# A change to a kernel

A Trainium2 kernel in raw Bass. Each change is traced through the code before it is run; then its result is given, and at the end why.

## The inputs

From the reference program:

~~~python
kernel_name = 'mk_pixart_seq_d1_seqx_r2_67aa4b'
~~~

The reference program's inputs, by name, type and shape:

~~~text
x: float32 [16, 1024, 512]
ctx_1024: float32 [16, 64, 512]
cond_1024: float32 [16, 512]
L0_xcond_Wq: float32 [512, 512]
L0_xcond_bq: float32 [512]
L0_xcond_Wkv: float32 [512, 1024]
L0_xcond_bkv: float32 [1024]
L0_xcond_Wp: float32 [512, 512]
L0_xcond_bp: float32 [512]
L0_xcond_Wss_q: float32 [512, 1024]
L0_xcond_bss_q: float32 [1024]
L0_xcond_Wss_kv: float32 [512, 1024]
L0_xcond_bss_kv: float32 [1024]
~~~

## The kernel

This version passes the check below. Parts that the changes do not touch are left out, as marked.

~~~python
from contextlib import ExitStack
import concourse.bass as bass
from concourse import mybir
ALU = mybir.AluOpType
ACT = mybir.ActivationFunctionType
F32 = mybir.dt.float32
F32R = mybir.dt.float32r
F16 = mybir.dt.float16
U32 = mybir.dt.uint32
AX_X = mybir.AxisListType.X
ABSMAX = bass.bass_isa.ReduceOp.absmax
P = 128
EPS = 1e-5
EXPONENT_BITS = 0x7F800000
V_TOP = 2.0 ** 14
def adaln_cross_attention(nc, x, ctx_in, cond, Wq, bq, Wkv, bkv, Wp, bp, Wss_q, bss_q, Wss_kv, bss_kv, out):
    B, LQ, H = x.shape
    LKV = ctx_in.shape[1]
    DH = 32
    NH = H // DH
    KC = H // P
    PER = LQ // P
    TILE = 4
    UNITS = B * PER
    PAIRS = NH // 2
    HPG = P // DH
    VC = DH + 1
    CT = B * LKV // P
    HALF = NH // 2
    BH = 8
    assert P == 2 * LKV and H == 512 and PER == 2 * TILE and NH == KC * HPG
    with ExitStack() as ctx:
        def sb(name, shape, dt, stack=ctx):
            return stack.enter_context(nc.sbuf_tensor(name, shape, dt))
        def psum(name, shape):
            return ctx.enter_context(nc.psum_tensor(name, shape, F32))
        def sem(name):
            return ctx.enter_context(nc.semaphore(name))
        ps_s = psum("ps_s", [P, 2, 512])
# ... lines 40 to 42 left out
        ps_v = psum("ps_v", [P, 2, 512])
        ident = sb("ident", [P, P], F32)
        wq = sb("wq", [P, KC, H], F32)
# ... lines 46 to 51 left out
        cx = k_all[:].rearrange("p b k l -> p (b k l)").rearrange("p (t d) -> p t d", t=CT)
        kb_hi = sb("kb_hi", [P, KC, HPG, LKV], F32R)
        kb_lo = sb("kb_lo", [P, KC, HPG, LKV], F32R)
        v_all = sb("v_all", [P, 2, B, PAIRS, DH], F16)
# ... lines 56 to 86 left out
        BSSQ, BSSKV, BQ, BK, BV = 0, 2 * KC, 4 * KC, 5 * KC, 6 * KC
        row_slots = pr[:].rearrange("p h l -> p (h l)").rearrange("p (s n) -> p s n", s=2)
        o_slot = o[:].rearrange("p h d -> p (h d)")
        brow = o_slot[0:7 * KC, 0:P]
        c_row = row_slots[0:B, 0, :]
        turned = [row_slots[:, 0, :], row_slots[:, 1, :], o_slot]
        v16 = [t[:].rearrange("p g n -> p (g n)").rearrange("p (s n) -> p s n", s=2) for t in (pt_hi, pt_lo)]
        bv_cols = o_slot.rearrange("p (k n) -> p k n", k=KC)
        bias_t = sb("bias_t", [P, 7 * KC], F32)
        c_t = sb("c_t", [P, KC, B], F32)
        silu_t = sb("silu_t", [P, KC, B], F32)
# ... lines 98 to 106 left out
            raw = sb("raw", [P, 8, KC * H], F32, scratch)
        xT_hi = sb("xT_hi", [P, 2, KC, 512], F32R)
        xT_lo = sb("xT_lo", [P, 2, KC, 512], F32R)
# ... lines 110 to 112 left out
        wk_raw = raw[:, 0, :].rearrange("p (k n) -> p k n", k=KC)
        wv_raw = raw[:, 2, :].rearrange("p (k n) -> p k n", k=KC)
        wss = [raw[:, 4 + 2 * a:6 + 2 * a, :].rearrange("p a n -> p (a n)").rearrange("p (k n) -> p k n", k=KC)
               for a in range(2)]
        mod_rows = [raw[0:B, 1 + 2 * a, 0:2 * H] for a in range(2)]
        wv_hi, wv_lo = xT_hi[:, 1], xT_lo[:, 1]
        wk_hi, wk_lo = wp_hi[:, :, :], wp_lo[:, :, :]
        cT_hi = [q_hi[:, 1], q_lo[:, 1]]
        cT_lo = [cT_rest[:, 0], cT_rest[:, 1]]
        wp_raw = xr[:, :, :]
        ld_small, ld_ctx, ld_ss, ld_ssq, ld_kv, ld_wq, ld_wp, ld_bp = (
            sem(n) for n in ("ld_small", "ld_ctx", "ld_ss", "ld_ssq", "ld_kv", "ld_wq", "ld_wp", "ld_bp"))
        id_zero, id_ready, zeros_ready, consts_ready, bd_ready = (
            sem(n) for n in ("id_zero", "id_ready", "zeros_ready", "consts_ready", "bd_ready"))
        small_turned, c_copied, c_exp, silu_step, mod_mm, mod_copied, mod_turned, mod_ready = (
            sem(n) for n in ("small_turned", "c_copied", "c_exp", "silu_step", "mod_mm", "mod_copied", "mod_turned",
                             "mod_ready"))
        bq_mm, bq_ready = sem("bq_mm"), sem("bq_ready")
        c_stats, c_mv, c_pool, cx_ready, cx_turned, c_mul, c_mod, cT_hi_done, cT_done = (
            sem(n) for n in ("c_stats", "c_mv", "c_pool", "cx_ready", "cx_turned", "c_mul", "c_mod", "cT_hi_done",
                             "cT_done"))
        wv_hi_done, wv_done, wk_hi_done, wk_done = (
            sem(n) for n in ("wv_hi_done", "wv_done", "wk_hi_done", "wk_done"))
        k_mm, k_ready, v_mm, v_copied, v_max, v_red, v_step, v_scaled, v_hi_done, v_lo_done, v_placed = (
            sem(n) for n in ("k_mm", "k_ready", "v_mm", "v_copied", "v_max", "v_red", "v_step", "v_scaled",
                             "v_hi_done", "v_lo_done", "v_placed"))
        wp_hi_done, wp_ready, bv_spread, bv_mm, bias_ready = (
            sem(n) for n in ("wp_hi_done", "wp_ready", "bv_spread", "bv_mm", "bias_ready"))
        x_loaded = [sem(f"x_loaded{i}") for i in range(4)]
# ... lines 142 to 159 left out
        def wait(eng, s, n):
            if not isinstance(n, int) or n > 0:
                eng.wait_ge(s, n)
        def unit(b, off):
            return PER * b + off
        def exists(b, off):
            return not isinstance(b, int) or 0 <= PER * b + off < UNITS
# ... lines 167 to 171 left out
        def every_step(eng, step, prime=None):
            if prime:
                prime()
            for i in range(PER):
                step(0, i)
            with eng.Fori(1, B - 1) as b:
                for i in range(PER):
                    step(b, i)
            for i in range(PER):
                step(B - 1, i)
            for i in range(4):
                step(B, i)
        block = ctx.enter_context(nc.Block())
        @block.sync
        def _(sp):
            sp.dma_start(c_row, cond).then_inc(ld_small, 16)
            for at, v, n in ((BSSQ, bss_q, 2 * KC), (BSSKV, bss_kv, 2 * KC), (BQ, bq, KC), (BK, bkv, 2 * KC)):
                sp.dma_start(brow[at:at + n, :], v.rearrange("(r c) -> r c", c=P)).then_inc(ld_small, 16)
            for w, v, s in ((wss[0], Wss_kv, ld_ss), (None, ctx_in, ld_ctx), (wss[1], Wss_q, ld_ssq), (wq[:, :, :], Wq, ld_wq)):
                if w is None:
                    sp.dma_start(cx, v.rearrange("b l d -> (b l) d").rearrange("(t p) d -> p t d", p=P)).then_inc(s, 16)
                else:
                    sp.dma_start(w, v.rearrange("(k p) n -> p k n", p=P)).then_inc(s, 16)
            for w, at in ((wv_raw, H), (wk_raw, 0)):
                sp.dma_start(w, Wkv[:, at:at + H].rearrange("(k p) n -> p k n", p=P)).then_inc(ld_kv, 16)
            sp.dma_start(bp_row[:, :], bp.rearrange("(a n) -> a n", a=1).partition_broadcast(P)).then_inc(ld_bp, 16)
            def load_x(b, off):
                if not exists(b, off):
                    return
                wait(sp, xh_ready, unit(b, off - 3))
                sp.dma_start(x_in[:, off % 4, :], x_units[unit(b, off)]).then_inc(x_loaded[off % 4], 16)
            def load_xr(b, off):
                if not exists(b, off):
                    return
                wait(sp, stored[off % 4], 16 * (2 * b + off // 4))
                sp.dma_start(xr[:, off % 4, :], x_units[unit(b, off)]).then_inc(xr_loaded[off % 4], 16)
            def step(b, i):
                load_x(b, i + 12)
                load_xr(b, i)
            for f in range(4):
                load_x(0, f)
            sp.dma_start(wp_raw, Wp.rearrange("(k p) n -> p k n", p=P)).then_inc(ld_wp, 16)
            for f in range(4, 12):
                load_x(0, f)
            sp.wait_ge(wp_ready, 1)
            sp.wait_ge(bv_mm, 1)
            for i in range(PER):
                step(0, i)
            with sp.Fori(1, B - 2) as b:
                for i in range(PER):
                    step(b, i)
            for b in (B - 2, B - 1):
                for i in range(PER):
                    step(b, i)
        @block.gpsimd
        def _(pool):
# ... lines 228 to 239 left out
            for par in range(2):
                rows = slice(LKV * par, LKV * (par + 1))
                pool.memset(vb[rows, 0, :, par, DH:VC], 1.0).then_inc(bd_ready, 1)
                pool.wait_ge(bd_ready, 3 + par)
            pool.wait_ge(c_mv, CT)
            pool.tensor_scalar(cveps[:, :], cmv[:, :, 1], EPS, 1.0, ALU.add, ALU.mult).then_inc(c_pool, 1)
            pool.wait_ge(c_pool, 1)
            pool.wait_ge(consts_ready, 4)
            pool.tensor_tensor(crstd[:, :], cveps[:, :], half_neg[:, :], ALU.pow).then_inc(c_pool, 1)
            def context_lo(n):
                m, half = n // 2, n % 2
                pool.wait_ge(cT_hi_done, n + 1)
                pool.tensor_tensor(cT_lo[half][:, m, :], turned[n % 3], cT_hi[half][:, m, :].bitcast(F32),
                                   ALU.subtract).then_inc(cT_done, 1)
            def value_scale(t):
                pool.wait_ge(v_max, t + 1)
                pool.partition_all_reduce(v_scale[:, t, :], v_inv[:, t, :], P,
                                          bass.bass_isa.ReduceOp.max).then_inc(v_red, 1)
                pool.wait_ge(v_step, 3 * (t + 1))
                rows = row_slots[:, t % 2, :].rearrange("p (h d) -> p h d", d=DH)
                pool.tensor_tensor(rows, rows, v_inv[:, t, :].unsqueeze(2).to_broadcast([P, NH, DH]), ALU.mult)\
                    .then_inc(v_scaled, 1)
            def moments(b, off):
                if not exists(b, off):
                    return
                s = off % 2
                wait(pool, xh_ready, unit(b, off - 1))
                wait(pool, ln_mv, upto(b, off))
                pool.tensor_tensor(nmv[:, s, :], mv[:, s, :], sign[:, :], ALU.mult).then_inc(ln_step, 1)
                wait(pool, ln_step, 3 * unit(b, off) + 1)
                pool.tensor_tensor(veps[:, s:s + 1], nmv[:, s, 1:2], eps[:, :], ALU.add).then_inc(ln_step, 1)
                wait(pool, ln_step, 3 * unit(b, off) + 2)
                pool.tensor_tensor(rstd[:, s:s + 1], veps[:, s:s + 1], half_neg[:, 0:1], ALU.pow)\
                    .then_inc(ln_step, 1)
            def await_moments(b, off):
                if exists(b, off):
                    wait(pool, xT_turned, unit(b, off - 1))
                    wait(pool, ln_step, 3 * upto(b, off))
            def normalise(b, off):
                if exists(b, off):
                    s = off % 2
                    pool.tensor_scalar(xh[:, s, :], x_in[:, off % 4, :], nmv[:, s, 0:1], rstd[:, s:s + 1],
                                       ALU.add, ALU.mult).then_inc(xh_ready, 1)
# ... lines 283 to 288 left out
            def scaled_wq(b, m):
                if not batch_exists(b):
                    return
                if m == 0:
                    wait(pool, w_tmp_done, KC * b)
                    pool.tensor_copy(cur_sc[:, :], one_sc[:, b, :]).then_inc(sc_staged, 1)
                    wait(pool, sc_staged, b + 1)
                wait(pool, w_done, KC * b + m)
                pool.tensor_tensor(w_tmp[:, :, :], wq[:, :, m * P:(m + 1) * P],
                                   cur_sc[:, :].unsqueeze(2).to_broadcast([P, KC, P]), ALU.mult)\
                    .then_inc(w_tmp_done, 1)
            def keys_lo(b):
                if not batch_exists(b):
                    return
                for r in range(HPG):
                    rows = slice(DH * r, DH * (r + 1))
                    wait(pool, kb_hi_done, HPG * b + r + 1)
                    pool.tensor_tensor(kb_lo[rows, :, r, :], k_all[rows, b, :, :], kb_hi[rows, :, r, :].bitcast(F32),
                                       ALU.subtract).then_inc(kb_done, 1)
                    wait(pool, kb_done, HPG * b + r + 1)
            def step(b, i):
                moments(b, i + 8)
                await_moments(b, i + 8)
                residual(b, i - 3)
                normalise(b, i + 8)
                if 1 <= i <= 4:
                    scaled_wq(b + 1, i - 1)
                if i == 7:
                    keys_lo(b + 1)
            def prime():
                for n in range(2 * KC):
                    context_lo(n)
                pool.wait_ge(mod_ready, 4)
                pool.wait_ge(ld_wq, 16)
                for m in range(KC):
                    scaled_wq(0, m)
                def layernorm(f):
                    moments(0, f)
                    await_moments(0, f)
                    normalise(0, f)
                layernorm(0)
                layernorm(1)
                for t in range(CT):
                    value_scale(t)
                for n in range(6):
                    layernorm(n + 2)
                    if n == 4:
                        keys_lo(0)
            every_step(pool, step, prime)
        @block.scalar
        def _(act):
            act.wait_ge(c_copied, 1)
            act.activation(sig_t[:, :, :], c_t[:, :, :], ACT.Exp, scale=-1.0).then_inc(c_exp, 1)
            for side in range(2):
                act.wait_ge(mod_mm, side + 1)
                banks = (ps_s, ps_v)[side]
                act.copy(mod_rows[side].rearrange("b (a n) -> b a n", a=2), banks[0:B, :, :]).then_inc(mod_copied, 1)
            for n in range(2 * KC):
                act.wait_ge(c_mod, n + 1)
                act.copy(cT_hi[n % 2][:, n // 2, :], turned[n % 3]).then_inc(cT_hi_done, 1)
            def turned_x(b, off):
                if not exists(b, off):
                    return
                s = (off // 4) % 2
                cols = slice(P * (off % 4), P * (off % 4 + 1))
                wait(act, xT_turned, upto(b, off))
                if off % 4 == 0:
                    wait(act, q_mm, unit(b, off - 4))
                act.copy(xT_hi[:, s, :, cols], ps_t[:, 0, :].rearrange("p (k n) -> p k n", k=KC))\
                   .then_inc(xT_hi_done, 1)
# ... lines 359 to 364 left out
            def keys_hi(b):
                if not batch_exists(b):
                    return
                wait(act, s_mm, 2 * PER * b)
                for r in range(HPG):
                    rows = slice(DH * r, DH * (r + 1))
                    act.copy(kb_hi[rows, :, r, :], k_all[rows, b, :, :]).then_inc(kb_hi_done, 1)
# ... lines 372 to 379 left out
            def query_bias(b):
                if not batch_exists(b):
                    return
                wait(act, q_done, PER * b)
                act.copy(cur_bq[:, :], bqT[:, b, :]).then_inc(bq_staged, 1)
                wait(act, bq_staged, b + 1)
# ... lines 386 to 393 left out
            def query(b, off):
                if not exists(b, off):
                    return
                s, m = (off // 4) % 2, off % 4
                wait(act, q_mm, upto(b, off))
                if m == 0:
                    wait(act, s_mm, 2 * unit(b, off - 4))
                act.activation(q_hi[:, s, m, :], ps_q[:, :], ACT.Identity, bias=cur_bq[:, m:m + 1])\
                   .then_inc(q_hi_done, 1)
            def scaled_wq_hi(b, m):
                if not batch_exists(b):
                    return
                wait(act, w_tmp_done, KC * b + m + 1)
                wait(act, q_mm, PER * (b - 1) + 4 + m + 1)
                act.copy(w_hi[:, :, m * P:(m + 1) * P], w_tmp[:, :, :]).then_inc(w_hi_done, 1)
            def step(b, i):
                turned_x(b, i + 7)
                turned_o(b, i - 3)
                if i == 1:
                    values(b)
                if i == 4:
                    query_bias(b + 1)
                if i == 7:
                    keys_hi(b + 1)
                turned_p(b, i - 1, 0)
                turned_p(b, i - 1, 1)
                query(b, i + 4)
                if exists(b, i):
                    wait(act, sub_done, 2 * upto(b, i))
                    act.activation(pr[:, :, :], pr[:, :, :], ACT.Exp).then_inc(exp_done, 1)
                if isinstance(b, int) and b == 0 and i == 0:
                    split_wp()
                if 1 <= i <= 4:
                    scaled_wq_hi(b + 1, i - 1)
                if exists(b, i - 4):
                    s = (i - 4) % 4
                    wait(act, y_ready, upto(b, i - 4))
                    act.dma_start(out_units[unit(b, i - 4)], xr[:, s, :]).then_inc(stored[s], 16)
            def split_wp():
                act.wait_ge(k_mm, 2 * KC)
                act.wait_ge(ld_wp, 16)
                act.copy(wp_hi[:, :, :], wp_raw).then_inc(wp_hi_done, 1)
            def prime():
                act.wait_ge(ld_kv, 32)
                act.copy(wv_hi, wv_raw).then_inc(wv_hi_done, 1)
                for m in range(KC):
                    scaled_wq_hi(0, m)
                act.copy(wk_hi, wk_raw).then_inc(wk_hi_done, 1)
                act.wait_ge(bq_ready, 1)
                query_bias(0)
                for t in range(CT + 1):
                    if t < CT:
                        act.wait_ge(v_mm, t + 1)
                        wait(act, v_lo_done, t - 1)
                        act.copy(row_slots[:, t % 2, :], ps_s[:, t % 2, :]).then_inc(v_copied, 1)
                    if t > 0:
                        act.wait_ge(v_scaled, t)
                        wait(act, v_placed, t - 2)
                        act.copy(v16[0][:, (t - 1) % 2, :], row_slots[:, (t - 1) % 2, :]).then_inc(v_hi_done, 1)
                act.wait_ge(wk_done, 1)
                for n in range(4):
                    turned_x(0, n)
                for n in range(4, 8):
                    query(0, n - 4)
                    if n == 4:
                        act.wait_ge(k_ready, KC)
                        act.wait_ge(bd_ready, 4)
                        keys_hi(0)
                    if n < 7:
                        turned_x(0, n)
            every_step(act, step, prime)
            for s in stored:
                act.wait_ge(s, 16 * (UNITS // 4))
        @block.vector
        def _(dve):
# ... lines 469 to 471 left out
            dve.wait_ge(c_exp, 1)
            dve.tensor_scalar(sig_t[:, :, :], sig_t[:, :, :], 1.0, None, ALU.add).then_inc(silu_step, 1)
            dve.wait_ge(silu_step, 1)
            dve.reciprocal(sig_t[:, :, :], sig_t[:, :, :]).then_inc(silu_step, 1)
# ... lines 476 to 484 left out
            def modulation(side):
                at, outs = ((BSSKV, (sc_kv[:, :, :], sh_kv[:, :, :])),
                            (BSSQ, (one_sc[:].rearrange("p b k -> p k b"), sh_q[:, :, :])))[side]
                dve.wait_ge(mod_turned, side + 1)
                ps = ps_t[:, side, 0:2 * KC * B].rearrange("p (m b) -> p m b", b=B)
                for part, (o_ap, plus) in enumerate(zip(outs, (1.0, 0.0))):
                    bias = bias_t[:, at + KC * part:at + KC * (part + 1)].unsqueeze(2).to_broadcast([P, KC, B])
                    dve.scalar_tensor_tensor(out=o_ap, in0=ps[:, KC * part:KC * (part + 1), :], scalar=plus,
                                             in1=bias, op0=ALU.add, op1=ALU.add).then_inc(mod_ready, 1)
            modulation(0)
            dve.wait_ge(c_pool, 2)
            for t in range(CT):
                dve.tensor_scalar(cx[:, t, :], cx[:, t, :], cmv[:, t, 0:1], crstd[:, t:t + 1],
                                  ALU.subtract, ALU.mult).then_inc(cx_ready, 1)
            modulation(1)
            for n in range(2 * KC):
                k, half = n // 2, n % 2
                seg = turned[n % 3].rearrange("p (b l) -> p b l", b=BH)
                sc = sc_kv[:, k, BH * half:BH * (half + 1)].unsqueeze(2).to_broadcast([P, BH, LKV])
                sh = sh_kv[:, k, BH * half:BH * (half + 1)].unsqueeze(2).to_broadcast([P, BH, LKV])
                if n == 0:
                    dve.wait_ge(mod_ready, 2)
                dve.wait_ge(cx_turned, n + 1)
                wait(dve, cT_done, n - 2)
                dve.tensor_tensor(seg, ps_t[:, n % 2, :].rearrange("p (b l) -> p b l", b=BH), sc, ALU.mult)\
                   .then_inc(c_mul, 1)
                dve.wait_ge(c_mul, n + 1)
                dve.tensor_tensor(seg, seg, sh, ALU.add).then_inc(c_mod, 1)
            dve.wait_ge(bq_mm, 1)
            dve.tensor_tensor(bqT[:].rearrange("p b m -> p m b"),
                              ps_q[:, 0:KC * B].rearrange("p (m b) -> p m b", b=B),
                              bias_t[:, BQ:BQ + KC].unsqueeze(2).to_broadcast([P, KC, B]), ALU.add)\
               .then_inc(bq_ready, 1)
            def keys(n):
                half, m = n // KC, n % KC
                dve.wait_ge(k_mm, n + 1)
                dve.tensor_scalar(k_all[:, BH * half:BH * (half + 1), m, :],
                                  ps_v[:, n % 2, :].rearrange("p (b l) -> p b l", b=BH),
                                  bias_t[:, BK + m:BK + m + 1], DH ** -0.5, ALU.add, ALU.mult).then_inc(k_ready, 1)
            def value_max(t):
                dve.wait_ge(v_copied, t + 1)
                dve.tensor_reduce(v_inv[:, t, :], row_slots[:, t % 2, :].rearrange("p (h d) -> p h d", d=DH),
                                  AX_X, ALU.max, apply_absolute_value=True).then_inc(v_max, 1)
            def value_power(t):
                dve.wait_ge(v_red, t + 1)
                dve.tensor_scalar(v_scale[:, t, :], v_scale[:, t, :], 1e-30, 1.0 / V_TOP, ALU.max, ALU.mult)\
                   .then_inc(v_step, 1)
                dve.wait_ge(v_step, 3 * t + 1)
                dve.tensor_scalar(v_scale[:, t, :].bitcast(U32), v_scale[:, t, :].bitcast(U32), EXPONENT_BITS, None,
                                  ALU.bitwise_and).then_inc(v_step, 1)
                dve.wait_ge(v_step, 3 * t + 2)
                dve.reciprocal(v_inv[:, t, :], v_scale[:, t, :]).then_inc(v_step, 1)
            def value_place(t):
                s = t % 2
                dve.wait_ge(v_hi_done, t + 1)
                dve.tensor_tensor(v16[1][:, s, :], row_slots[:, s, :], v16[0][:, s, :], ALU.subtract)\
                   .then_inc(v_lo_done, 1)
                dve.wait_ge(v_lo_done, t + 1)
                for part in range(2):
                    for hb in range(2):
                        for par in range(2):
                            src = v16[part][LKV * hb:LKV * (hb + 1), s, :]\
                                .rearrange("p (g e d) -> p g e d", e=2, d=DH)[:, :, par, :]
                            last = dve.tensor_copy(v_all[LKV * par:LKV * (par + 1), part, 2 * t + hb, :, :], src)
                last.then_inc(v_placed, 1)
            def stats(b, off):
                if exists(b, off):
                    wait(dve, ln_mv, unit(b, off))
                    wait(dve, x_loaded[off % 4], 16 * (2 * b + off // 4 + 1))
                    dve.bn_stats(st[:, :], x_in[:, off % 4, :]).then_inc(ln_bn, 1)
            def await_stats(b, off):
                if exists(b, off):
                    wait(dve, xh_ready, unit(b, off - 1))
                    wait(dve, ln_bn, upto(b, off))
            def mean_var(b, off):
                if exists(b, off):
                    dve.bn_aggr(mv[:, off % 2, :], st[:, :]).then_inc(ln_mv, 1)
            def turned_x(b, off):
                if not exists(b, off):
                    return
                s = (off // 4) % 2
                cols = slice(P * (off % 4), P * (off % 4 + 1))
                wait(dve, xT_hi_done, upto(b, off))
                dve.tensor_tensor(xT_lo[:, s, :, cols], ps_t[:, 0, :].rearrange("p (k n) -> p k n", k=KC),
                                  xT_hi[:, s, :, cols].bitcast(F32), ALU.subtract).then_inc(xT_done, 1)
# ... lines 570 to 622 left out
            def query(b, off):
                if not exists(b, off):
                    return
                s, m = (off // 4) % 2, off % 4
                wait(dve, q_hi_done, upto(b, off))
                dve.scalar_tensor_tensor(out=q_lo[:, s, m, :], in0=ps_q[:, :], scalar=cur_bq[:, m:m + 1],
                                         in1=q_hi[:, s, m, :].bitcast(F32), op0=ALU.add, op1=ALU.subtract)\
                   .then_inc(q_done, 1)
            def scaled_wq_lo(b, m):
                if not batch_exists(b):
                    return
                wait(dve, w_hi_done, KC * b + m + 1)
                cols = slice(P * m, P * (m + 1))
                dve.tensor_tensor(w_lo[:, :, cols], w_tmp[:, :, :], w_hi[:, :, cols].bitcast(F32), ALU.subtract)\
                   .then_inc(w_done, 1)
            def step(b, i):
                stats(b, i + 8)
                await_stats(b, i + 8)
                turned_x(b, i + 7)
                mean_var(b, i + 8)
                turned_o(b, i - 3)
                if i == 2 and batch_exists(b):
                    wait(dve, rscale_done, unit(b, 0))
                    dve.tensor_copy(cur_vs[:, :], v_scale_b[:, b, :]).then_inc(vs_staged, 1)
                    wait(dve, vs_staged, b + 1)
                normalise_o(b, i - 2)
                result(b, i - 4)
                softmax_shift(b, i)
                turned_p(b, i - 1, 0)
                turned_p(b, i - 1, 1)
                query(b, i + 4)
                if isinstance(b, int) and b == 0 and i == 0:
                    output_bias()
                    split_wp()
                if 1 <= i <= 4:
                    scaled_wq_lo(b + 1, i - 1)
# ... lines 659 to 662 left out
            def output_bias():
                dve.wait_ge(bv_mm, 1)
                dve.wait_ge(ld_bp, 16)
                dve.tensor_tensor(bp_row[:, :], ps_o[:, :], bp_row[:, :], ALU.add).then_inc(bias_ready, 1)
            def prime():
                def all_stats(f):
                    stats(0, f)
                    await_stats(0, f)
                    mean_var(0, f)
                dve.wait_ge(wv_hi_done, 1)
                dve.tensor_tensor(wv_lo, wv_raw, wv_hi.bitcast(F32), ALU.subtract).then_inc(wv_done, 1)
                for m in range(KC):
                    scaled_wq_lo(0, m)
                dve.wait_ge(wk_hi_done, 1)
                dve.tensor_tensor(wk_lo, wk_raw, wk_hi.bitcast(F32), ALU.subtract).then_inc(wk_done, 1)
                dve.tensor_copy(bv_cols, bias_t[:, BV:BV + KC].unsqueeze(2).to_broadcast([P, KC, P]))\
                   .then_inc(bv_spread, 1)
                all_stats(0)
                all_stats(1)
                for t in range(CT + 1):
                    if t < CT:
                        value_max(t)
                    if t > 0:
                        value_place(t - 1)
                    if t < CT:
                        value_power(t)
                dve.wait_ge(v_step, 3 * CT)
                dve.tensor_copy(v_scale_b[:].rearrange("p (t e) h -> p t e h", e=2),
                                v_scale[:].unsqueeze(2).to_broadcast([P, CT, 2, NH])).then_inc(vs_spread, 1)
                dve.wait_ge(vs_spread, 1)
                for n in range(8):
                    if n < 6:
                        all_stats(n + 2)
                    keys(n)
                    if n >= 4:
                        query(0, n - 4)
                    if n < 7:
                        turned_x(0, n)
            every_step(dve, step, prime)
        @block.tensor
        def _(pe):
            pe.wait_ge(id_ready, 1)
            pe.wait_ge(ld_small, 16 * 5)
            pe.transpose(ps_t[:, 0, 0:7 * KC], brow, ident[0:7 * KC, 0:7 * KC]).then_inc(small_turned, 1)
            for k in range(KC):
                last = pe.transpose(ps_t[:, 1, B * k:B * (k + 1)], c_row[:, P * k:P * (k + 1)], ident[0:B, 0:B])
            last.then_inc(small_turned, 1)
            pe.wait_ge(silu_step, 3)
            for side, landed in enumerate((ld_ss, ld_ssq)):
                banks = (ps_s, ps_v)[side]
                pe.wait_ge(landed, 16)
                for a in range(2):
                    for k in range(KC):
                        last = pe.matmul(banks[0:B, a, :], silu_t[:, k, :], wss[side][:, k, H * a:H * (a + 1)],
                                         start=(k == 0), stop=(k == KC - 1))
                last.then_inc(mod_mm, 1)
                pe.wait_ge(mod_copied, side + 1)
                for m in range(2 * KC):
                    last = pe.transpose(ps_t[:, side, B * m:B * (m + 1)], mod_rows[side][:, P * m:P * (m + 1)],
                                        ident[0:B, 0:B])
                last.then_inc(mod_turned, 1)
            pe.wait_ge(mod_ready, 4)
            for n in range(2 * KC):
                k, half = n // 2, n % 2
                wait(pe, c_mul, n - 1)
                for t in range(4):
                    pe.wait_ge(cx_ready, 4 * half + t + 1)
                    last = pe.transpose(ps_t[:, n % 2, P * t:P * (t + 1)], cx[:, 4 * half + t, P * k:P * (k + 1)],
                                        ident[:, :])
                last.then_inc(cx_turned, 1)
            pe.wait_ge(ld_wq, 16)
            for m in range(KC):
                for k in range(KC):
                    last = pe.matmul(ps_q[:, B * m:B * (m + 1)], wq[:, k, P * m:P * (m + 1)], sh_q[:, k, :],
                                     start=(k == 0), stop=(k == KC - 1))
            last.then_inc(bq_mm, 1)
            def split_product(dst, terms):
                last = None
                for n, (a, b) in enumerate((terms(p, k) for p in ((0, 0), (0, 1), (1, 0)) for k in range(KC))):
                    last = pe.matmul(dst, a, b, start=(n == 0), stop=(n == 3 * KC - 1))
                return last
            def value_rows(t):
                wait(pe, v_copied, t - 1)
                half, cols = t // 4, slice(P * (t % 4), P * (t % 4 + 1))
                split_product(ps_s[:, t % 2, :], lambda p, k: (
                    (cT_hi, cT_lo)[p[0]][half][:, k, cols], (wv_hi, wv_lo)[p[1]][:, k, :])).then_inc(v_mm, 1)
            def key_rows(n):
                half, m = n // KC, n % KC
                wait(pe, k_ready, n - 1)
                split_product(ps_v[:, n % 2, :], lambda p, k: (
                    (wk_hi, wk_lo)[p[0]][:, k, P * m:P * (m + 1)],
                    (cT_hi, cT_lo)[p[1]][half][:, k, :])).then_inc(k_mm, 1)
            def bias_product():
                pe.wait_ge(bv_spread, 1)
                pe.wait_ge(ld_wp, 16)
                for k in range(KC):
                    last = pe.matmul(ps_o[:, :], bv_cols[:, k, :], wp_raw[:, k, :], start=(k == 0), stop=(k == KC - 1))
                last.then_inc(bv_mm, 1)
            def turn_x(b, off):
                if not exists(b, off):
                    return
                wait(pe, xh_ready, upto(b, off))
                wait(pe, xT_done, unit(b, off))
                wait(pe, pt_done, 2 * unit(b, off - 9) + 1)
                for k in range(KC):
                    last = pe.transpose(ps_t[:, 0, P * k:P * (k + 1)], xh[:, off % 2, P * k:P * (k + 1)], ident[:, :])
                last.then_inc(xT_turned, 1)
            def project(b, off):
                if not exists(b, off):
                    return
                s, m = (off // 4) % 2, off % 4
                if m == 0:
                    wait(pe, xT_done, upto(b, off + 3))
                if off % PER < 4:
                    wait(pe, w_done, KC * (b + off // PER) + m + 1)
                wait(pe, q_done, unit(b, off))
                cols = slice(P * m, P * (m + 1))
                n = 0
                for w, xt in ((w_hi, xT_hi), (w_hi, xT_lo), (w_lo, xT_hi)):
                    for k in range(KC):
                        last = pe.matmul(ps_q[:, :], w[:, k, cols], xt[:, s, k, :], start=(n == 0),
                                         stop=(n == 3 * KC - 1))
                        n += 1
                last.then_inc(q_mm, 1)
# ... lines 787 to 859 left out
            def step(b, i):
                score(b, i)
                turn_p(b, i - 1)
                project(b, i + 4)
                project_out(b, i - 3)
                turn_x(b, i + 8)
                turn_o(b, i - 2)
                weigh(b, i - 1)
                if isinstance(b, int) and b == 0 and i == 0:
                    bias_product()
            def prime():
                pe.wait_ge(cT_done, 2 * KC)
                pe.wait_ge(wv_done, 1)
                for t in range(CT):
                    value_rows(t)
                pe.wait_ge(wk_done, 1)
                pe.wait_ge(bq_ready, 1)
                for n in range(2 * KC):
                    key_rows(n)
                    if n >= 4:
                        project(0, n - 4)
                    turn_x(0, n)
            every_step(pe, step, prime)
_INS = ["x", "ctx_1024", "cond_1024", "L0_xcond_Wq", "L0_xcond_bq", "L0_xcond_Wkv", "L0_xcond_bkv", "L0_xcond_Wp",
        "L0_xcond_bp", "L0_xcond_Wss_q", "L0_xcond_bss_q", "L0_xcond_Wss_kv", "L0_xcond_bss_kv"]
_OUTS = [((16, 1024, 512), "float32")]
def kernel(**inputs):
# ... lines 887 to 892 left out
    for name in _INS:
        a = _np.ascontiguousarray(inputs[name])
        arrays[f"in_{name}_dram"] = a
        args.append(nc.dram_tensor(f"in_{name}_dram", a.shape, _mybir.dt.from_np(a.dtype), kind="ExternalInput").ap())
    for i, (shape, dtype) in enumerate(_OUTS):
        dt = _mybir.dt.from_np(_np.dtype(dtype))
        args.append(nc.dram_tensor(f"out_{i}_dram", shape, dt, kind="ExternalOutput").ap())
# ... lines 900 to 903 left out
~~~

## The check

Each version is built for the chip and then run in the instruction-level simulator with its race detector on. The run must end, and the outputs must be finite and agree with the reference within bounds. A version can fail by a data race, a semaphore race, a deadlock, NaN or inf, wrong values, a read of memory that it has not written, or a refusal by the build. The simulator fills memory that was never written with NaN and refuses most reads of bytes that still belong to an earlier tile. The race detector takes semaphore waits and drains, with what follows from them, as order. Queue order serves between TensorE's matmuls and transposes, except in the row-tile case below; on another engine it does not order a compute instruction's write after an earlier compute instruction's read, whatever the distance. It also counts as data races, when nothing orders them, two engines on one PSUM bank and 32-partition quadrant, reads included; two matmuls from different row tiles of one tiling mode into one bank and quadrant; and two Pool instructions in which different Q7 cores both read or both write the same 16 partitions, the cores being counted from each operand's start partition. A wait on an engine's compute instruction covers its earlier compute instructions. Most reads of SBUF or PSUM bytes last written under another tensor's name are refused, padding included.

## Change 1, to the kernel above

~~~diff
--- before.py
+++ after.py
@@ -89,7 +89,6 @@
         o_slot = o[:].rearrange("p h d -> p (h d)")
         brow = o_slot[0:7 * KC, 0:P]
         c_row = row_slots[0:B, 0, :]
-        turned = [row_slots[:, 0, :], row_slots[:, 1, :], o_slot]
         v16 = [t[:].rearrange("p g n -> p (g n)").rearrange("p (s n) -> p s n", s=2) for t in (pt_hi, pt_lo)]
         bv_cols = o_slot.rearrange("p (k n) -> p k n", k=KC)
         bias_t = sb("bias_t", [P, 7 * KC], F32)
@@ -115,13 +114,15 @@
         wss = [raw[:, 4 + 2 * a:6 + 2 * a, :].rearrange("p a n -> p (a n)").rearrange("p (k n) -> p k n", k=KC)
                for a in range(2)]
         mod_rows = [raw[0:B, 1 + 2 * a, 0:2 * H] for a in range(2)]
+        TURNED = 3
+        turned = [raw[:, 4, H * a:H * (a + 1)] for a in range(TURNED)]
         wv_hi, wv_lo = xT_hi[:, 1], xT_lo[:, 1]
         wk_hi, wk_lo = wp_hi[:, :, :], wp_lo[:, :, :]
         cT_hi = [q_hi[:, 1], q_lo[:, 1]]
         cT_lo = [cT_rest[:, 0], cT_rest[:, 1]]
         wp_raw = xr[:, :, :]
-        ld_small, ld_ctx, ld_ss, ld_ssq, ld_kv, ld_wq, ld_wp, ld_bp = (
-            sem(n) for n in ("ld_small", "ld_ctx", "ld_ss", "ld_ssq", "ld_kv", "ld_wq", "ld_wp", "ld_bp"))
+        ld_small, ld_ctx, ld_ss, ld_ssq, ld_wv, ld_wk, ld_wq, ld_wp, ld_bp = (
+            sem(n) for n in ("ld_small", "ld_ctx", "ld_ss", "ld_ssq", "ld_wv", "ld_wk", "ld_wq", "ld_wp", "ld_bp"))
         id_zero, id_ready, zeros_ready, consts_ready, bd_ready = (
             sem(n) for n in ("id_zero", "id_ready", "zeros_ready", "consts_ready", "bd_ready"))
         small_turned, c_copied, c_exp, silu_step, mod_mm, mod_copied, mod_turned, mod_ready = (
@@ -133,9 +134,9 @@
                              "cT_done"))
         wv_hi_done, wv_done, wk_hi_done, wk_done = (
             sem(n) for n in ("wv_hi_done", "wv_done", "wk_hi_done", "wk_done"))
-        k_mm, k_ready, v_mm, v_copied, v_max, v_red, v_step, v_scaled, v_hi_done, v_lo_done, v_placed = (
+        k_mm, k_ready, v_mm, v_copied, v_max, v_red, v_step, v_scaled, v_hi_done, v_lo_done, v_hi_placed, v_placed = (
             sem(n) for n in ("k_mm", "k_ready", "v_mm", "v_copied", "v_max", "v_red", "v_step", "v_scaled",
-                             "v_hi_done", "v_lo_done", "v_placed"))
+                             "v_hi_done", "v_lo_done", "v_hi_placed", "v_placed"))
         wp_hi_done, wp_ready, bv_spread, bv_mm, bias_ready = (
             sem(n) for n in ("wp_hi_done", "wp_ready", "bv_spread", "bv_mm", "bias_ready"))
         x_loaded = [sem(f"x_loaded{i}") for i in range(4)]
@@ -181,19 +182,25 @@
                 step(B - 1, i)
             for i in range(4):
                 step(B, i)
+        def place(copy, part, t):
+            for hb in range(2):
+                for par in range(2):
+                    src = v16[part][LKV * hb:LKV * (hb + 1), t % 2, :]\
+                        .rearrange("p (g e d) -> p g e d", e=2, d=DH)[:, :, par, :]
+                    last = copy(v_all[LKV * par:LKV * (par + 1), part, 2 * t + hb, :, :], src)
+            return last
         block = ctx.enter_context(nc.Block())
         @block.sync
         def _(sp):
             sp.dma_start(c_row, cond).then_inc(ld_small, 16)
             for at, v, n in ((BSSQ, bss_q, 2 * KC), (BSSKV, bss_kv, 2 * KC), (BQ, bq, KC), (BK, bkv, 2 * KC)):
                 sp.dma_start(brow[at:at + n, :], v.rearrange("(r c) -> r c", c=P)).then_inc(ld_small, 16)
-            for w, v, s in ((wss[0], Wss_kv, ld_ss), (None, ctx_in, ld_ctx), (wss[1], Wss_q, ld_ssq), (wq[:, :, :], Wq, ld_wq)):
-                if w is None:
-                    sp.dma_start(cx, v.rearrange("b l d -> (b l) d").rearrange("(t p) d -> p t d", p=P)).then_inc(s, 16)
-                else:
-                    sp.dma_start(w, v.rearrange("(k p) n -> p k n", p=P)).then_inc(s, 16)
-            for w, at in ((wv_raw, H), (wk_raw, 0)):
-                sp.dma_start(w, Wkv[:, at:at + H].rearrange("(k p) n -> p k n", p=P)).then_inc(ld_kv, 16)
+            sp.dma_start(wss[0], Wss_kv.rearrange("(k p) n -> p k n", p=P)).then_inc(ld_ss, 16)
+            sp.dma_start(cx, ctx_in.rearrange("b l d -> (b l) d").rearrange("(t p) d -> p t d", p=P)).then_inc(ld_ctx, 16)
+            sp.dma_start(wss[1], Wss_q.rearrange("(k p) n -> p k n", p=P)).then_inc(ld_ssq, 16)
+            sp.dma_start(wv_raw, Wkv[:, H:2 * H].rearrange("(k p) n -> p k n", p=P)).then_inc(ld_wv, 16)
+            sp.dma_start(wq[:, :, :], Wq.rearrange("(k p) n -> p k n", p=P)).then_inc(ld_wq, 16)
+            sp.dma_start(wk_raw, Wkv[:, 0:H].rearrange("(k p) n -> p k n", p=P)).then_inc(ld_wk, 16)
             sp.dma_start(bp_row[:, :], bp.rearrange("(a n) -> a n", a=1).partition_broadcast(P)).then_inc(ld_bp, 16)
             def load_x(b, off):
                 if not exists(b, off):
@@ -247,9 +254,9 @@
             pool.wait_ge(consts_ready, 4)
             pool.tensor_tensor(crstd[:, :], cveps[:, :], half_neg[:, :], ALU.pow).then_inc(c_pool, 1)
             def context_lo(n):
-                m, half = n // 2, n % 2
+                half, m = n // KC, n % KC
                 pool.wait_ge(cT_hi_done, n + 1)
-                pool.tensor_tensor(cT_lo[half][:, m, :], turned[n % 3], cT_hi[half][:, m, :].bitcast(F32),
+                pool.tensor_tensor(cT_lo[half][:, m, :], turned[n % TURNED], cT_hi[half][:, m, :].bitcast(F32),
                                    ALU.subtract).then_inc(cT_done, 1)
             def value_scale(t):
                 pool.wait_ge(v_max, t + 1)
@@ -320,20 +327,19 @@
                     context_lo(n)
                 pool.wait_ge(mod_ready, 4)
                 pool.wait_ge(ld_wq, 16)
-                for m in range(KC):
-                    scaled_wq(0, m)
                 def layernorm(f):
                     moments(0, f)
                     await_moments(0, f)
                     normalise(0, f)
                 layernorm(0)
-                layernorm(1)
                 for t in range(CT):
                     value_scale(t)
-                for n in range(6):
-                    layernorm(n + 2)
-                    if n == 4:
-                        keys_lo(0)
+                    if t < KC:
+                        scaled_wq(0, t)
+                    if t < 6:
+                        layernorm(t + 1)
+                layernorm(7)
+                keys_lo(0)
             every_step(pool, step, prime)
         @block.scalar
         def _(act):
@@ -343,9 +349,14 @@
                 act.wait_ge(mod_mm, side + 1)
                 banks = (ps_s, ps_v)[side]
                 act.copy(mod_rows[side].rearrange("b (a n) -> b a n", a=2), banks[0:B, :, :]).then_inc(mod_copied, 1)
+            act.wait_ge(ld_wv, 16)
+            act.copy(wv_hi, wv_raw).then_inc(wv_hi_done, 1)
             for n in range(2 * KC):
                 act.wait_ge(c_mod, n + 1)
-                act.copy(cT_hi[n % 2][:, n // 2, :], turned[n % 3]).then_inc(cT_hi_done, 1)
+                act.copy(cT_hi[n // KC][:, n % KC, :], turned[n % TURNED]).then_inc(cT_hi_done, 1)
+                if n == KC - 1:
+                    act.wait_ge(ld_wk, 16)
+                    act.copy(wk_hi, wk_raw).then_inc(wk_hi_done, 1)
             def turned_x(b, off):
                 if not exists(b, off):
                     return
@@ -434,11 +445,6 @@
                 act.wait_ge(ld_wp, 16)
                 act.copy(wp_hi[:, :, :], wp_raw).then_inc(wp_hi_done, 1)
             def prime():
-                act.wait_ge(ld_kv, 32)
-                act.copy(wv_hi, wv_raw).then_inc(wv_hi_done, 1)
-                for m in range(KC):
-                    scaled_wq_hi(0, m)
-                act.copy(wk_hi, wk_raw).then_inc(wk_hi_done, 1)
                 act.wait_ge(bq_ready, 1)
                 query_bias(0)
                 for t in range(CT + 1):
@@ -447,20 +453,27 @@
                         wait(act, v_lo_done, t - 1)
                         act.copy(row_slots[:, t % 2, :], ps_s[:, t % 2, :]).then_inc(v_copied, 1)
                     if t > 0:
-                        act.wait_ge(v_scaled, t)
-                        wait(act, v_placed, t - 2)
-                        act.copy(v16[0][:, (t - 1) % 2, :], row_slots[:, (t - 1) % 2, :]).then_inc(v_hi_done, 1)
-                act.wait_ge(wk_done, 1)
-                for n in range(4):
+                        value_hi(t - 1)
+                    if t < KC:
+                        scaled_wq_hi(0, t)
+                    if t == 1:
+                        act.wait_ge(wk_done, 1)
+                    if 1 <= t <= KC:
+                        turned_x(0, t - 1)
+                    if t > KC:
+                        query(0, t - KC - 1)
+                for n in range(KC, 7):
                     turned_x(0, n)
-                for n in range(4, 8):
-                    query(0, n - 4)
-                    if n == 4:
-                        act.wait_ge(k_ready, KC)
-                        act.wait_ge(bd_ready, 4)
-                        keys_hi(0)
-                    if n < 7:
-                        turned_x(0, n)
+                act.wait_ge(k_ready, KC)
+                act.wait_ge(bd_ready, 4)
+                keys_hi(0)
+            def value_hi(t):
+                act.wait_ge(v_scaled, t + 1)
+                wait(act, v_placed, t - 1)
+                wait(act, v_hi_placed, t - 1)
+                act.copy(v16[0][:, t % 2, :], row_slots[:, t % 2, :]).then_inc(v_hi_done, 1)
+                act.wait_ge(v_hi_done, t + 1)
+                place(act.copy, 0, t).then_inc(v_hi_placed, 1)
             every_step(act, step, prime)
             for s in stored:
                 act.wait_ge(s, 16 * (UNITS // 4))
@@ -496,21 +509,27 @@
             for t in range(CT):
                 dve.tensor_scalar(cx[:, t, :], cx[:, t, :], cmv[:, t, 0:1], crstd[:, t:t + 1],
                                   ALU.subtract, ALU.mult).then_inc(cx_ready, 1)
-            modulation(1)
+            dve.wait_ge(wv_hi_done, 1)
+            dve.tensor_tensor(wv_lo, wv_raw, wv_hi.bitcast(F32), ALU.subtract).then_inc(wv_done, 1)
             for n in range(2 * KC):
-                k, half = n // 2, n % 2
-                seg = turned[n % 3].rearrange("p (b l) -> p b l", b=BH)
+                half, k = n // KC, n % KC
+                seg = turned[n % TURNED].rearrange("p (b l) -> p b l", b=BH)
                 sc = sc_kv[:, k, BH * half:BH * (half + 1)].unsqueeze(2).to_broadcast([P, BH, LKV])
                 sh = sh_kv[:, k, BH * half:BH * (half + 1)].unsqueeze(2).to_broadcast([P, BH, LKV])
                 if n == 0:
                     dve.wait_ge(mod_ready, 2)
                 dve.wait_ge(cx_turned, n + 1)
-                wait(dve, cT_done, n - 2)
+                wait(dve, cT_done, n - TURNED + 1)
                 dve.tensor_tensor(seg, ps_t[:, n % 2, :].rearrange("p (b l) -> p b l", b=BH), sc, ALU.mult)\
                    .then_inc(c_mul, 1)
                 dve.wait_ge(c_mul, n + 1)
                 dve.tensor_tensor(seg, seg, sh, ALU.add).then_inc(c_mod, 1)
-            dve.wait_ge(bq_mm, 1)
+                if n == 0:
+                    modulation(1)
+                if n == KC:
+                    dve.wait_ge(wk_hi_done, 1)
+                    dve.tensor_tensor(wk_lo, wk_raw, wk_hi.bitcast(F32), ALU.subtract).then_inc(wk_done, 1)
+            dve.wait_ge(bq_mm, KC)
             dve.tensor_tensor(bqT[:].rearrange("p b m -> p m b"),
                               ps_q[:, 0:KC * B].rearrange("p (m b) -> p m b", b=B),
                               bias_t[:, BQ:BQ + KC].unsqueeze(2).to_broadcast([P, KC, B]), ALU.add)\
@@ -540,13 +559,7 @@
                 dve.tensor_tensor(v16[1][:, s, :], row_slots[:, s, :], v16[0][:, s, :], ALU.subtract)\
                    .then_inc(v_lo_done, 1)
                 dve.wait_ge(v_lo_done, t + 1)
-                for part in range(2):
-                    for hb in range(2):
-                        for par in range(2):
-                            src = v16[part][LKV * hb:LKV * (hb + 1), s, :]\
-                                .rearrange("p (g e d) -> p g e d", e=2, d=DH)[:, :, par, :]
-                            last = dve.tensor_copy(v_all[LKV * par:LKV * (par + 1), part, 2 * t + hb, :, :], src)
-                last.then_inc(v_placed, 1)
+                place(dve.tensor_copy, 1, t).then_inc(v_placed, 1)
             def stats(b, off):
                 if exists(b, off):
                     wait(dve, ln_mv, unit(b, off))
@@ -669,35 +682,33 @@
                     stats(0, f)
                     await_stats(0, f)
                     mean_var(0, f)
-                dve.wait_ge(wv_hi_done, 1)
-                dve.tensor_tensor(wv_lo, wv_raw, wv_hi.bitcast(F32), ALU.subtract).then_inc(wv_done, 1)
-                for m in range(KC):
-                    scaled_wq_lo(0, m)
-                dve.wait_ge(wk_hi_done, 1)
-                dve.tensor_tensor(wk_lo, wk_raw, wk_hi.bitcast(F32), ALU.subtract).then_inc(wk_done, 1)
                 dve.tensor_copy(bv_cols, bias_t[:, BV:BV + KC].unsqueeze(2).to_broadcast([P, KC, P]))\
                    .then_inc(bv_spread, 1)
                 all_stats(0)
-                all_stats(1)
                 for t in range(CT + 1):
                     if t < CT:
                         value_max(t)
                     if t > 0:
-                        value_place(t - 1)
+                        keys(t - 1)
                     if t < CT:
                         value_power(t)
+                    if t > 0:
+                        value_place(t - 1)
+                    if t < KC:
+                        scaled_wq_lo(0, t)
+                    if t < 6:
+                        all_stats(t + 1)
+                    if 1 <= t <= KC:
+                        turned_x(0, t - 1)
+                    if t > KC:
+                        query(0, t - KC - 1)
                 dve.wait_ge(v_step, 3 * CT)
                 dve.tensor_copy(v_scale_b[:].rearrange("p (t e) h -> p t e h", e=2),
                                 v_scale[:].unsqueeze(2).to_broadcast([P, CT, 2, NH])).then_inc(vs_spread, 1)
                 dve.wait_ge(vs_spread, 1)
-                for n in range(8):
-                    if n < 6:
-                        all_stats(n + 2)
-                    keys(n)
-                    if n >= 4:
-                        query(0, n - 4)
-                    if n < 7:
-                        turned_x(0, n)
+                all_stats(7)
+                for n in range(KC, 7):
+                    turned_x(0, n)
             every_step(dve, step, prime)
         @block.tensor
         def _(pe):
@@ -708,34 +719,44 @@
                 last = pe.transpose(ps_t[:, 1, B * k:B * (k + 1)], c_row[:, P * k:P * (k + 1)], ident[0:B, 0:B])
             last.then_inc(small_turned, 1)
             pe.wait_ge(silu_step, 3)
-            for side, landed in enumerate((ld_ss, ld_ssq)):
-                banks = (ps_s, ps_v)[side]
+            def modulate(side, landed):
                 pe.wait_ge(landed, 16)
                 for a in range(2):
                     for k in range(KC):
-                        last = pe.matmul(banks[0:B, a, :], silu_t[:, k, :], wss[side][:, k, H * a:H * (a + 1)],
-                                         start=(k == 0), stop=(k == KC - 1))
+                        last = pe.matmul((ps_s, ps_v)[side][0:B, a, :], silu_t[:, k, :],
+                                         wss[side][:, k, H * a:H * (a + 1)], start=(k == 0), stop=(k == KC - 1))
                 last.then_inc(mod_mm, 1)
+            def turn_modulation(side):
                 pe.wait_ge(mod_copied, side + 1)
                 for m in range(2 * KC):
                     last = pe.transpose(ps_t[:, side, B * m:B * (m + 1)], mod_rows[side][:, P * m:P * (m + 1)],
                                         ident[0:B, 0:B])
                 last.then_inc(mod_turned, 1)
-            pe.wait_ge(mod_ready, 4)
-            for n in range(2 * KC):
-                k, half = n // 2, n % 2
+            def turn_context(n):
+                half, k = n // KC, n % KC
                 wait(pe, c_mul, n - 1)
                 for t in range(4):
                     pe.wait_ge(cx_ready, 4 * half + t + 1)
                     last = pe.transpose(ps_t[:, n % 2, P * t:P * (t + 1)], cx[:, 4 * half + t, P * k:P * (k + 1)],
                                         ident[:, :])
                 last.then_inc(cx_turned, 1)
-            pe.wait_ge(ld_wq, 16)
-            for m in range(KC):
+            def shift_product(m):
                 for k in range(KC):
                     last = pe.matmul(ps_q[:, B * m:B * (m + 1)], wq[:, k, P * m:P * (m + 1)], sh_q[:, k, :],
                                      start=(k == 0), stop=(k == KC - 1))
-            last.then_inc(bq_mm, 1)
+                last.then_inc(bq_mm, 1)
+            modulate(0, ld_ss)
+            turn_modulation(0)
+            modulate(1, ld_ssq)
+            pe.wait_ge(mod_ready, 2)
+            turn_context(0)
+            turn_modulation(1)
+            pe.wait_ge(mod_ready, 4)
+            pe.wait_ge(ld_wq, 16)
+            for m in range(KC):
+                turn_context(m + 1)
+                shift_product(m)
+            turn_context(5)
             def split_product(dst, terms):
                 last = None
                 for n, (a, b) in enumerate((terms(p, k) for p in ((0, 0), (0, 1), (1, 0)) for k in range(KC))):
@@ -868,16 +889,26 @@
                 if isinstance(b, int) and b == 0 and i == 0:
                     bias_product()
             def prime():
-                pe.wait_ge(cT_done, 2 * KC)
+                pe.wait_ge(cT_done, KC)
                 pe.wait_ge(wv_done, 1)
-                for t in range(CT):
-                    value_rows(t)
+                value_rows(0)
+                turn_context(6)
+                turn_context(7)
                 pe.wait_ge(wk_done, 1)
                 pe.wait_ge(bq_ready, 1)
-                for n in range(2 * KC):
+                key_rows(0)
+                for n in range(1, CT):
+                    if n == KC:
+                        pe.wait_ge(cT_done, 2 * KC)
+                    value_rows(n)
                     key_rows(n)
-                    if n >= 4:
-                        project(0, n - 4)
+                    if n <= KC:
+                        turn_x(0, n - 1)
+                    else:
+                        project(0, n - KC - 1)
+                turn_x(0, KC)
+                project(0, KC - 1)
+                for n in range(KC + 1, 2 * KC):
                     turn_x(0, n)
             every_step(pe, step, prime)
 _INS = ["x", "ctx_1024", "cond_1024", "L0_xcond_Wq", "L0_xcond_bq", "L0_xcond_Wkv", "L0_xcond_bkv", "L0_xcond_Wp",
~~~

### Trace

1. Hunks, in order.
- `turned` leaves `row_slots`/`o_slot` for `raw[:, 4, H*a:H*(a+1)]`, with TURNED = 3.
- `ld_kv` becomes `ld_wv` and `ld_wk`; `v_hi_placed` is new.
- `place` is shared: ACT places part 0 and DVE part 1 of `v_all`.
- SP issues explicit loads in a new order.
- Pool: context order is now (half, m) = (n // KC, n % KC), and `scaled_wq` and layernorms are mixed into the value loop.
- ACT: the `wv_hi` copy follows the modulation copies, `wk_hi` follows n = 3, and the prime is merged.
- DVE: `wv_lo` comes before the context loop, `modulation(1)` after n = 0, `wk_lo` after n = 4, `bq_mm` is awaited at KC, and the prime is merged.
- PE: `modulate(1)` precedes `turn_context(0)`, `turn_modulation(1)` follows it, contexts 6 and 7 move into the prime, and value and key rows alternate.

2. Shapes of the new `turned`. A `raw` row is KC*H = 2048 fp32, 8 KiB; segments end at 1536. Each is [128, 512], legal for DVE, ACT and Pool. Row 4 belongs to `wss[0]`. Does DVE overwrite weights still being read? The first write waits `cx_turned >= 1`, a PE increment after both `modulate` calls. That wait closes it.

3. Rotation of `turned`. n = 3 reuses slot 0 and waits `cT_done >= 1`. Pool's `context_lo(0)` reads slot 0 after `cT_hi_done >= 1`, so ACT's read is covered as well. n = 7 waits for 5, covering n = 4. Closed by `wait(dve, cT_done, n - TURNED + 1)`.

4. PSUM banks of `ps_t`. `modulation(0)` reads bank 0, and PE waits `mod_ready >= 2` before `turn_context(0)` writes there. `turn_modulation(1)` uses bank 1 and `turn_context(1)` follows `mod_ready >= 4`. Context 2 waits `c_mul >= 1`, context 5 waits 4, context 7 waits 6. `turn_x(0, 0)` writes bank 0 after `xh_ready >= 1`, which Pool raises after all eight `context_lo`, hence after the last `c_mul`. No conflict.

5. Is there a cycle? DVE's `wv_lo` needs `wv_hi_done`, which ACT gives after `mod_mm >= 2`; PE gives that before it needs `cx_ready`. DVE at n = 1 needs `cx_turned` 2, and PE needs `mod_ready` 4 first, raised by DVE after n = 0. At n = 4 DVE waits for `wk_hi_done`, given after `c_mod` 4. PE's prime waits `cT_done >= 4`, reachable with contexts 0 to 5 turned; 6 and 7 then follow. No cycle.

6. Value loop. At t = 0 PE runs `value_rows(0)`; ACT copies, and DVE runs max, then `value_power(0)` after Pool's reduce. At t = 1 `keys(0)` needs `k_mm` 1, available before `value_rows(1)`. `key_rows(2)` waits `k_ready` 1. `value_hi(0)` waits `v_scaled` 1. `scaled_wq(0, 1)` waits `w_done` 1, from DVE at t = 0. In a middle trip, n = 4, PE waits `cT_done` 8, already reachable. At t = 8 ACT and DVE run `query(0, 3)`, for which PE's `project(0, 3)` comes after `turn_x(0, 4)`; Pool gave `xh` 5 at t = 3. It progresses.

7. `v16[0]` reuse: `value_hi(2)` waits `v_placed >= 1` and `v_hi_placed >= 1`, covering both readers of slot 0. The copies read what ACT wrote after `v_hi_done`. `values` is left out, but batch 0's part 0 was placed at t = 0, covered by ACT's own `v_hi_placed >= 6` at t = 7.

8. Aliasing of `raw`. `raw = sb(..., scratch)` stands in an inner block whose stack closes before `xT_hi` and `xT_lo` are allocated at the outer indentation. The space released by `raw` is therefore what they take. The opening line of the block is left out, so that nothing precedes `raw` in it is an inference from the layout. Sizes: `xT_hi` is 2*4*512*4 = 16 KiB, two rows of `raw`; `xT_lo` is the next two. Then `xT_hi[:, 0]` is row 0 (`wk_raw`), `xT_hi[:, 1]` row 1, `xT_lo[:, 0]` row 2 (`wv_raw`), `xT_lo[:, 1]` row 3. The choice of rows 0 and 2 for raw weights and 1 and 3 for `mod_rows` fits this exactly: `wv_hi` and `wv_lo` avoid their sources.

9. `wv_hi` over `mod_rows[0]` (row 1). The ACT copy follows its wait `mod_mm >= 2`. PE's second `modulate` follows `turn_modulation(0)` in its queue, and a wait on it covers PE's earlier compute instructions. Those reads are finished. Closed.

10. `wv_lo` over `mod_rows[1]` (row 3). Writer of the row: ACT's second copy, `mod_rows[1]`, `mod_copied` 2. Reader: PE's `turn_modulation(1)`, `pe.transpose(ps_t[:, side, ...], mod_rows[side][:, P * m:P * (m + 1)], ...)`, now after `turn_context(0)`. Overwriter: DVE's `dve.tensor_tensor(wv_lo, wv_raw, ...)`, now before the context loop. What orders it after the transposes? Its waits are `wv_hi_done >= 1`, from ACT after `mod_mm >= 2`, and earlier `c_pool` and `mod_turned >= 1`. `mod_mm` 2 precedes the transposes in PE's queue, so it does not cover them. `mod_turned >= 2` is awaited only inside `modulation(1)`, which DVE now reaches after `wv_lo` and context 0. The old order had `wv_lo` in the prime, after `modulation(1)`. Nothing orders this pair.

11. Which symptom? After `mod_copied` 2 PE needs only eight small transposes, while ACT must still copy 2048 elements, about 1.9 µs by the Trainium skill's ScalarE activation page, before DVE starts. The reads probably come first with the right bytes, so the report is an unordered PE read and DVE write. If `cx_ready` were late, PE would read bytes last written as `xT_lo`.

12. Row 0: `turned_x(0, 0)` on ACT writes `xT_hi[:, 0]` after `wk_done`, so `wk_raw` is dead. DVE's `xT_lo[:, 0]` write follows `xT_hi_done`, hence `wk_done` and the earlier `wv_lo`. Both close. What sits over row 4 is in left-out lines and is not judged.

13. Weighing: semaphore counts, rotation and banks hold. The one fault is the early `wv_lo` over `mod_rows[1]`, unordered on every schedule provided `xT_lo[:, 1]` takes row 3 as step 8 infers. The forecast is a data race, with a refused stale read as the less likely form.

Verdict before the run: it fails with a data race (chance of passing: 14 in 100).

### Result

The version failed with a data race.

~~~text
RaceCondition: Single-core race (core 0)
WRITE(xT_lo) without proper synchronization with prior op READ(raw) which is PE instruction #34, but this WRITE is only synchronized with PE instructions through #29.
Prior Instruction I-3085 :  PE Matmult wait:S[mod_copied]>=2 out=[dt.float32@ps_t_set+512:[[1024, 128], [1, 16]]] in=[dt.float32@ident_set:[[128, 16], [1, 16]], dt.float32@raw_set+6144:[[16384, 16], [1, 128]]] start_tensor_calc=True stop_tensor_calc=True is_transpose=True tile_size=(32, 128) tile_position=(0, 0) 
Current Instruction I-1726 : DVE TensorTensor wait:S[wv_hi_done]>=1 out=[dt.float32r@xT_lo_set+2048:[[4096, 128], [1, 2048]]] in=[dt.float32@raw_set+4096:[[16384, 128], [1, 2048]], dt.float32@xT_hi_set+2048:[[4096, 128], [1, 2048]]] op=AluOpType.subtract  update:S[wv_done]++1
~~~

## Trying a fix

Step 10 found the reported fault: I-1726 is DVE's `wv_lo` write to `xT_lo`, I-3085 a transpose of `mod_rows[1]`, PE #34, beyond the covered #29. DVE needs `mod_turned` 2 first.

Step 6 missed a second fault. Pool's `layernorm(6)` at t = 5 waits for `xT_turned` 5, which `turn_x(0, 4)` gives only after PE's loop. At n = 7, `project(0, 2)` waits for `q_done` 2. DVE gives that at t = 6, after `value_power(6)` has waited for `v_red` 7. Pool raises it in `value_scale(6)`, behind `layernorm(6)`. That is a cycle. Moving `layernorm(6)` behind the value loop opens it and leaves the other engines' merged order alone.

~~~diff
--- before.py
+++ after.py
@@ -337,6 +337,7 @@
                     if t < KC:
                         scaled_wq(0, t)
-                    if t < 6:
+                    if t < 5:
                         layernorm(t + 1)
+                layernorm(6)
                 layernorm(7)
                 keys_lo(0)
@@ -511,4 +512,5 @@
                                   ALU.subtract, ALU.mult).then_inc(cx_ready, 1)
             dve.wait_ge(wv_hi_done, 1)
+            dve.wait_ge(mod_turned, 2)
             dve.tensor_tensor(wv_lo, wv_raw, wv_hi.bitcast(F32), ALU.subtract).then_inc(wv_done, 1)
             for n in range(2 * KC):
~~~

The new wait covers the transposes of `mod_rows[1]`. PE reaches them with `mod_ready` 2, `cx_ready` 4 and `mod_copied` 2, all given before DVE blocks, so it adds no cycle. Pool still runs eight layernorms in order; `all_stats(7)` needs `xh_ready` 6, which `layernorm(5)` gives. The value loop then reaches t = 8 on every engine. The remaining risk is an overlap or a count in the left-out lines, such as whatever lies over row 4. Chance of passing: 83 in 100.

The patched version passed the check.

In the run neither the race nor a deadlock is left. The trip t = 8 named above exists on ACT and DVE alone; the value loops of Pool and PE end at 7. No run tested either hunk alone, so the second is not proven, and the patched version was not run on a chip. The patch cures the race with the order it lacked. It gives up the overlap of `wv_lo` with `turn_context(0)` and `turn_modulation(1)`, and one layernorm's place in the value loop. `wv_lo` could instead follow `modulation(1)`.

## Why change 1 failed

The deciding rule is the check's: an overwrite by another engine must be ordered after the read by semaphore waits or drains and what follows from them, and a wait on an engine's compute instruction covers its earlier compute instructions but not its later ones. Before the change `wv_lo` stood in the prime, after `modulation(1)` had awaited `mod_turned` 2. The Trainium skill's overview calls unsynchronised access to one memory a real hazard, so a chip could be harmed, though the reads would likely come first (not run).

The second fault's rule is that queues run in order: a wait holds back every later increment of its engine. Before the change Pool ran `layernorm(2)` and the later ones after the whole value loop, so no `value_scale` stood behind one of those.

The trace in hindsight. The forecast was right. Step 10 decided it: `mod_mm` 2 does not cover the later transposes. The message confirms the overlap of `xT_lo[:, 1]` with `mod_rows[1]` that step 8 inferred; its offsets are within each tensor and do not give the whole layout.

Step 6's "It progresses" is false: it did not follow `layernorm(6)` to its fifth `xT_turned`, and the race report came before any deadlock could show. Step 13's "The one fault" is therefore false too. The cycle was traced by hand; no run reported it.

The last sentence of step 11 does not hold either. All eight `cx_ready` increments stand before `wv_lo` in DVE's queue, so a late `cx_ready` also delays the overwrite. PE would have to fall behind DVE after `cx_ready` 4 to read the new bytes.

Step 8 rested on left-out lines. Step 12 left row 4's overlay open; the patched version keeps `turned` in row 4 and passes the check.

To carry over. When a write into an overlaid buffer moves earlier, find the last accesses through every old name on those bytes and the waits that cover them. When loops are merged across engines, follow each wait to its increment through all queues up to the last trips.
